# Expert stage: output-bias accumulation moved from the next tile's preparation into the current tile's late experts

A Trainium2 kernel in raw Bass, reviewed for correctness before it was run.

## The reference

~~~python
import numpy as np
import jax
import jax.numpy as jnp
def _softmax(x, axis=-1):
    return jax.nn.softmax(x, axis=axis)
def _gelu(x):
    return jax.nn.gelu(x, approximate=True)
def _silu(x):
    return jax.nn.silu(x)
def _sigmoid(x):
    return jax.nn.sigmoid(x)
def _layernorm(x, axis=-1, eps=1e-05):
    m = jnp.mean(x, axis=axis, keepdims=True)
    v = jnp.var(x, axis=axis, keepdims=True)
    return (x - m) / jnp.sqrt(v + eps)
def _scatter_add(tgt, idx, src, axis=0):
    return tgt.at[idx].add(src)
def _segment_sum(src, seg, n):
    return jax.ops.segment_sum(src, seg, n)
kernel_name = 'mk_gps_d1_gnn_r8_ccc980'
def setup_inputs(seed: int=0):
    np.random.seed(seed)
    _w = jnp.asarray
    def _rec_inputs():
        import jax
        import jax.numpy as jnp
        _gk = jax.random.key(seed)
        x = -0.0003713 + 1 * jax.random.normal(jax.random.fold_in(_gk, 1), (6250, 256), jnp.float32)
        src = jax.random.randint(jax.random.fold_in(_gk, 2), (200000,), 0, 6250, jnp.int32)
        dst = jnp.minimum((6250 * jax.random.uniform(jax.random.fold_in(_gk, 3), (200000,)) ** 2.0).astype(jnp.int32), 49999)
        _o = jnp.argsort(dst, stable=True)
        src = src[_o]
        dst = dst[_o]
        return (x, src, dst)
    x, src, dst = _rec_inputs()
    def _L0_gnn_setup():
        import jax, jax.numpy as jnp
        import numpy as np
        N_NODES = 6250
        N_EDGES = 100000
        IN_DIM = 256
        N_HEADS = 4
        HEAD_DIM = 64
        NEG_SLOPE = 0.2
        def _gat_conv(x, edge_index, W, att_src, att_dst):
            n = x.shape[0]
            loops = jnp.arange(n, dtype=edge_index.dtype)
            src = jnp.concatenate([edge_index[0], loops])
            dst = jnp.concatenate([edge_index[1], loops])
            xp = (x @ W).reshape(n, N_HEADS, HEAD_DIM)
            a_src = jnp.einsum('nhc,hc->nh', xp, att_src)
            a_dst = jnp.einsum('nhc,hc->nh', xp, att_dst)
            e = jax.nn.leaky_relu(a_src[src] + a_dst[dst], NEG_SLOPE)
            e_max = jax.ops.segment_max(e, dst, num_segments=n)
            e_exp = jnp.exp(e - e_max[dst])
            denom = jax.ops.segment_sum(e_exp, dst, num_segments=n)
            alpha = e_exp / denom[dst]
            out = jax.ops.segment_sum(alpha[:, :, None] * xp[src], dst, num_segments=n)
            return out.reshape(n, N_HEADS * HEAD_DIM)
        key = jax.random.key(seed)
        k1, k2, k3, k4, k5 = jax.random.split(key, 5)
        x = jax.random.normal(k1, (N_NODES, IN_DIM), dtype=jnp.float32)
        edge_index = jax.random.randint(k2, (2, N_EDGES), 0, N_NODES, dtype=jnp.int64)
        w_scale = (2.0 / (IN_DIM + N_HEADS * HEAD_DIM)) ** 0.5
        W = jax.random.normal(k3, (IN_DIM, N_HEADS * HEAD_DIM), dtype=jnp.float32) * w_scale
        a_scale = (2.0 / (1 + HEAD_DIM)) ** 0.5
        att_src = jax.random.normal(k4, (N_HEADS, HEAD_DIM), dtype=jnp.float32) * a_scale
        att_dst = jax.random.normal(k5, (N_HEADS, HEAD_DIM), dtype=jnp.float32) * a_scale
        return {'x': x, 'edge_index': edge_index, 'W': W, 'att_src': att_src, 'att_dst': att_dst}
    _L0_gnn_all = _L0_gnn_setup()
    _L0_gnn_in = {k: v for k, v in _L0_gnn_all.items() if k in ('W', 'att_src', 'att_dst')}
    del _L0_gnn_all
    def _L0_mix_setup():
        import math
        import jax, jax.numpy as jnp
        import numpy as np
        EPS_DIV = 1e-07
        EPS_NORM = 1e-12
        def _l2_normalize(x, axis):
            n = jnp.sqrt(jnp.sum(x * x, axis=axis, keepdims=True))
            return x / jnp.maximum(n, EPS_NORM)
        key = jax.random.key(seed)
        ks = jax.random.split(key, 5)
        b, N, C = (8, 512, 256)
        x = jax.random.normal(ks[0], (b, N, C), dtype=jnp.float32)
        W_qkv = jax.random.normal(ks[1], (C, 3 * C), dtype=jnp.float32) * (1.0 / math.sqrt(C))
        b_qkv = jax.random.normal(ks[2], (3 * C,), dtype=jnp.float32) * 0.02
        W_out = jax.random.normal(ks[3], (C, C), dtype=jnp.float32) * (1.0 / math.sqrt(C))
        b_out = jax.random.normal(ks[4], (C,), dtype=jnp.float32) * 0.02
        return {'x': x, 'W_qkv': W_qkv, 'b_qkv': b_qkv, 'W_out': W_out, 'b_out': b_out}
    _L0_mix_all = _L0_mix_setup()
    _L0_mix_in = {k: v for k, v in _L0_mix_all.items() if k in ('W_qkv', 'b_qkv', 'W_out', 'b_out')}
    del _L0_mix_all
    def _L0_ffn_setup():
        import jax, jax.numpy as jnp
        import numpy as np
        BN_EPS = 0.001
        def _bn(h, g, b, m, v):
            return g * (h - m) * jax.lax.rsqrt(v + BN_EPS) + b
        key = jax.random.key(seed)
        ks = jax.random.split(key, 8)
        B, F, Df = (256, 64, 256)
        E, H, D = (8, 256, 256)
        s1 = 1.0 / np.sqrt(Df)
        s2 = 1.0 / np.sqrt(H)
        return {'x': jax.random.normal(ks[0], (B, F, Df), jnp.float32), 'Wr': jax.random.normal(ks[1], (Df, E), jnp.float32) * s1, 'br': jnp.zeros((E,), jnp.float32), 'W1': jax.random.normal(ks[2], (E, Df, H), jnp.float32) * s1, 'b1': jnp.zeros((E, H), jnp.float32), 'g1': jnp.ones((E, H), jnp.float32), 'be1': jnp.zeros((E, H), jnp.float32), 'm1': jnp.zeros((E, H), jnp.float32), 'v1': jnp.ones((E, H), jnp.float32), 'W2': jax.random.normal(ks[3], (E, H, H), jnp.float32) * s2, 'b2': jnp.zeros((E, H), jnp.float32), 'g2': jnp.ones((E, H), jnp.float32), 'be2': jnp.zeros((E, H), jnp.float32), 'm2': jnp.zeros((E, H), jnp.float32), 'v2': jnp.ones((E, H), jnp.float32), 'Wo': jax.random.normal(ks[4], (E, H, D), jnp.float32) * s2, 'bo': jnp.zeros((E, D), jnp.float32)}
    _L0_ffn_all = _L0_ffn_setup()
    _L0_ffn_in = {k: v for k, v in _L0_ffn_all.items() if k in ('Wr', 'br', 'W1', 'b1', 'g1', 'be1', 'm1', 'v1', 'W2', 'b2', 'g2', 'be2', 'm2', 'v2', 'Wo', 'bo')}
    del _L0_ffn_all
    return {'x': x, 'src': src, 'dst': dst, 'L0_gnn_W': _L0_gnn_in['W'], 'L0_gnn_att_src': _L0_gnn_in['att_src'], 'L0_gnn_att_dst': _L0_gnn_in['att_dst'], 'L0_mix_W_qkv': _L0_mix_in['W_qkv'], 'L0_mix_b_qkv': _L0_mix_in['b_qkv'], 'L0_mix_W_out': _L0_mix_in['W_out'], 'L0_mix_b_out': _L0_mix_in['b_out'], 'L0_ffn_Wr': _L0_ffn_in['Wr'], 'L0_ffn_br': _L0_ffn_in['br'], 'L0_ffn_W1': _L0_ffn_in['W1'], 'L0_ffn_b1': _L0_ffn_in['b1'], 'L0_ffn_g1': _L0_ffn_in['g1'], 'L0_ffn_be1': _L0_ffn_in['be1'], 'L0_ffn_m1': _L0_ffn_in['m1'], 'L0_ffn_v1': _L0_ffn_in['v1'], 'L0_ffn_W2': _L0_ffn_in['W2'], 'L0_ffn_b2': _L0_ffn_in['b2'], 'L0_ffn_g2': _L0_ffn_in['g2'], 'L0_ffn_be2': _L0_ffn_in['be2'], 'L0_ffn_m2': _L0_ffn_in['m2'], 'L0_ffn_v2': _L0_ffn_in['v2'], 'L0_ffn_Wo': _L0_ffn_in['Wo'], 'L0_ffn_bo': _L0_ffn_in['bo']}
def reference(x, src, dst, L0_gnn_W, L0_gnn_att_src, L0_gnn_att_dst, L0_mix_W_qkv, L0_mix_b_qkv, L0_mix_W_out, L0_mix_b_out, L0_ffn_Wr, L0_ffn_br, L0_ffn_W1, L0_ffn_b1, L0_ffn_g1, L0_ffn_be1, L0_ffn_m1, L0_ffn_v1, L0_ffn_W2, L0_ffn_b2, L0_ffn_g2, L0_ffn_be2, L0_ffn_m2, L0_ffn_v2, L0_ffn_Wo, L0_ffn_bo):
    import jax
    import jax.numpy as jnp
    def _L0_gnn_ref(x, edge_index, W, att_src, att_dst):
        import jax, jax.numpy as jnp
        import numpy as np
        N_NODES = 6250
        N_EDGES = 100000
        IN_DIM = 256
        N_HEADS = 4
        HEAD_DIM = 64
        NEG_SLOPE = 0.2
        def _gat_conv(x, edge_index, W, att_src, att_dst):
            n = x.shape[0]
            loops = jnp.arange(n, dtype=edge_index.dtype)
            src = jnp.concatenate([edge_index[0], loops])
            dst = jnp.concatenate([edge_index[1], loops])
            xp = (x @ W).reshape(n, N_HEADS, HEAD_DIM)
            a_src = jnp.einsum('nhc,hc->nh', xp, att_src)
            a_dst = jnp.einsum('nhc,hc->nh', xp, att_dst)
            e = jax.nn.leaky_relu(a_src[src] + a_dst[dst], NEG_SLOPE)
            e_max = jax.ops.segment_max(e, dst, num_segments=n)
            e_exp = jnp.exp(e - e_max[dst])
            denom = jax.ops.segment_sum(e_exp, dst, num_segments=n)
            alpha = e_exp / denom[dst]
            out = jax.ops.segment_sum(alpha[:, :, None] * xp[src], dst, num_segments=n)
            return out.reshape(n, N_HEADS * HEAD_DIM)
        y = _gat_conv(x, edge_index, W, att_src, att_dst)
        return jax.nn.relu(y)
    def _L0_mix_ref(x, W_qkv, b_qkv, W_out, b_out):
        import math
        import jax, jax.numpy as jnp
        import numpy as np
        EPS_DIV = 1e-07
        EPS_NORM = 1e-12
        def _l2_normalize(x, axis):
            n = jnp.sqrt(jnp.sum(x * x, axis=axis, keepdims=True))
            return x / jnp.maximum(n, EPS_NORM)
        b, N, C = x.shape
        qkv = x @ W_qkv + b_qkv
        q, k, v = jnp.split(qkv, 3, axis=2)
        q = q - jnp.mean(q, axis=2, keepdims=True)
        k = k - jnp.mean(k, axis=2, keepdims=True)
        q2 = q * q
        k2 = k * k
        q2s = jnp.sum(q2, axis=2, keepdims=True)
        k2s = jnp.sum(k2, axis=2, keepdims=True)
        k2 = _l2_normalize(k2 / (k2s + EPS_DIV), axis=-2)
        q2 = _l2_normalize(q2 / (q2s + EPS_DIV), axis=-1)
        kv = jnp.einsum('bnc,bnd->bcd', k2, v)
        t2 = jnp.einsum('bnc,bcd->bnd', q2, kv) / math.sqrt(N)
        attn = v + t2
        return attn @ W_out + b_out
    def _L0_ffn_ref(x, Wr, br, W1, b1, g1, be1, m1, v1, W2, b2, g2, be2, m2, v2, Wo, bo):
        import jax, jax.numpy as jnp
        import numpy as np
        BN_EPS = 0.001
        def _bn(h, g, b, m, v):
            return g * (h - m) * jax.lax.rsqrt(v + BN_EPS) + b
        feat = jnp.mean(x, axis=0)
        w = jax.nn.softmax(feat @ Wr + br, axis=-1)
        h = jnp.einsum('bfd,edh->bfeh', x, W1) + b1
        h = jax.nn.relu(_bn(h, g1, be1, m1, v1))
        h = jnp.einsum('bfeh,ehk->bfek', h, W2) + b2
        h = jax.nn.relu(_bn(h, g2, be2, m2, v2))
        y = jnp.einsum('bfeh,ehd->bfed', h, Wo) + bo
        return jnp.einsum('bfed,fe->bfd', y, w)
    edge_index = jnp.stack([src, dst])
    xn = _layernorm(x, axis=-1)
    x = x + _L0_gnn_ref(xn, edge_index, L0_gnn_W, L0_gnn_att_src, L0_gnn_att_dst) + _L0_mix_ref(xn[None], L0_mix_W_qkv, L0_mix_b_qkv, L0_mix_W_out, L0_mix_b_out)[0]
    x = x + _L0_ffn_ref(_layernorm(x, axis=-1)[None], L0_ffn_Wr, L0_ffn_br, L0_ffn_W1, L0_ffn_b1, L0_ffn_g1, L0_ffn_be1, L0_ffn_m1, L0_ffn_v1, L0_ffn_W2, L0_ffn_b2, L0_ffn_g2, L0_ffn_be2, L0_ffn_m2, L0_ffn_v2, L0_ffn_Wo, L0_ffn_bo)[0]
    return x
_drawn_inputs = setup_inputs
def setup_inputs(seed=0):
    import zlib
    import numpy as np
    out = dict(_drawn_inputs(seed))
    spreads = {'L0_ffn_br': (0.0, 0.318),
     'L0_ffn_b1': (0.0, 0.449),
     'L0_ffn_g1': (1.0, 0.2),
     'L0_ffn_be1': (0.0, 0.455),
     'L0_ffn_m1': (0.0, 0.442),
     'L0_ffn_v1': (1.0, 0.6),
     'L0_ffn_b2': (0.0, 0.32),
     'L0_ffn_g2': (1.0, 0.2),
     'L0_ffn_be2': (0.0, 0.336),
     'L0_ffn_m2': (0.0, 0.332),
     'L0_ffn_v2': (1.0, 0.6),
     'L0_ffn_bo': (0.0, 0.1)}
    factors = {'L0_mix_b_out': 4.111}
    for name, (base, spread) in spreads.items():
        noise = np.random.default_rng([zlib.crc32(name.encode()), seed]).standard_normal(out[name].shape)
        drawn = base * np.exp(spread * noise) if base else spread * noise
        out[name] = jnp.asarray(drawn.astype(out[name].dtype))
    for name, factor in factors.items():
        out[name] = (out[name] * factor).astype(out[name].dtype)
    return out
~~~

## The kernel before

This version passed the check below.

Parts that the change does not touch are left out, as marked.

~~~python
from contextlib import ExitStack
import numpy as np
import concourse.bass as bass
from concourse import mybir
ALU = mybir.AluOpType
ACT = mybir.ActivationFunctionType
AX = mybir.AxisListType.X
F32 = mybir.dt.float32
BF16 = mybir.dt.bfloat16
I32 = mybir.dt.int32
P = 128
N, D = 6250, 256
HEADS, HD = 4, 64
NB = -(-N // P)
NPAD = NB * P
EDGES = 200000
CH = 4
GE = CH * P
NG = -(-EDGES // GE)
NX = NB - 1
SV = 8
NS = -(-(NG + NX) // SV)
NVT = 448
TT = NVT * CH // P
LROWS = NVT + 1
NODST = 7000
BIG = 1.0e34
HC = HD + 1
RW = HEADS * HC
TW = RW + HEADS
MW = 2 * D + 2
E, LN_EPS, BN_EPS, DIV_EPS, NORM_EPS = 8, 1e-5, 1e-3, 1e-7, 1e-12
IB = 7
NI = NB // IB
IN_ = IB * P
HN = IN_ // 2
SLOPE = 0.2
ONE = 1
C_ID, C_IOTA, C_VALID, C_GLAST, C_THR, C_W = 0, P, 2 * P, 2 * P + NB, 2 * P + NB + 1, 2 * P + NB + 2
# ... lines 40 to 53 left out
class Mem:
# ... lines 55 to 57 left out
    def sb(self, name, shape, dt=F32):
        return self.ctx.enter_context(self.nc.sbuf_tensor(name, shape, dt))
    def ps(self, name, shape, dt=F32):
        return self.ctx.enter_context(self.nc.psum_tensor(name, shape, dt))
    def sem(self, name):
        Mem.sems.append(self.nc.alloc_semaphore(name=name))
# ... lines 64 to 97 left out
def edge_lists(nc, io, dr, K, W):
    with ExitStack() as ctx:
# ... lines 100 to 127 left out
        with nc.Block() as block:
# ... lines 129 to 150 left out
            def _(pool):
                pool.wait_ge(idx_ready, ONE + 1)
                for k, name in enumerate(("src", "dst")):
                    pool.indirect_dma_start(xrows[:, k, :], None, io[name],
                                            bass.IndirectOffsetOnAxis(ap=gidx[:, 0:1], axis=0)).then_inc(gathered, 16)
            @block.tensor
# ... lines 157 to 173 left out
            def _(dve):
# ... lines 175 to 178 left out
                dve.tensor_copy(base[0:1, 0:NG], first_i[:]).then_inc(firsts_f, 1)
                link(dve.tensor_scalar(first_i[:], first_i[:], 7, None, ALU.arith_shift_right))
                link(dve.tensor_copy(blkf[0:1, 0:NG], first_i[:]))
                dve.wait_ge(consts_in, 32)
                link(dve.tensor_copy(blkf[0:1, NG:NG + NX], row[0:1, NG:NG + NX]))
                link(dve.tensor_copy(K.cstb[:], K.cst[:, 0:2 * P]))
                dve.wait_ge(first_bc, ONE + 1)
                link(dve.tensor_scalar(below[:], ps_row[:, 0:NG], K.cst[:, C_THR:C_THR + 1], None, ALU.is_lt))
                link(dve.tensor_reduce(cnt[:, 0:1], below[:], AX, ALU.add))
                link(dve.tensor_scalar(cnt[:, 1:2], cnt[:, 0:1], -1.0, 0.0, ALU.add, ALU.max))
                link(dve.tensor_scalar(cnt[:, 2:3], cnt[:, 0:1], 0.0, -1.0e6, ALU.is_equal, ALU.mult))
                dve.tensor_copy(gidx[:], cnt[:, 1:2]).then_inc(idx_ready, 1)
                dve.wait_ge(pen_t, ONE + 1)
                link(dve.tensor_scalar(base[:], blkf[:], float(P), None, ALU.mult))
                link(dve.tensor_tensor(base[0:1, NG:NG + NX], base[0:1, NG:NG + NX], ps_pen[0:1, 1:1 + NX], ALU.add))
                link(dve.memset(brk[:], 0.0))
# ... lines 195 to 234 left out
def weights(nc, K, W):
    with ExitStack() as ctx:
# ... lines 237 to 248 left out
        with nc.Block() as block:
# ... lines 250 to 275 left out
            def _(dve):
# ... lines 277 to 284 left out
                for i in range(2):
                    link(dve.tensor_reduce(mean[:, 3 * i:3 * i + 2], wqkv[:, :, i * D:(i + 1) * D], AX, ALU.add))
                    link(dve.tensor_reduce(mean[:, 3 * i + 2:3 * i + 3], bqkv[:, i * D:(i + 1) * D], AX, ALU.add))
                link(dve.tensor_scalar(mean[:], mean[:], 1.0 / D, None, ALU.mult))
                for i, (w, b) in enumerate(((K.wq, K.bq), (K.wk, K.bk))):
                    for kh in range(2):
                        link(dve.tensor_scalar(w[:, kh, :], wqkv[:, kh, i * D:(i + 1) * D],
                                               mean[:, 3 * i + kh:3 * i + kh + 1], None, ALU.subtract))
                    link(dve.tensor_scalar(b[:], bqkv[:, i * D:(i + 1) * D],
                                           mean[:, 3 * i + 2:3 * i + 3], None, ALU.subtract))
                dve.engine_nop().then_inc(bq_ready, 1)
                dve.tensor_copy(bvr[:], bc(bvc[:], 2, P)).then_inc(bvr_ready, 1)
                link(dve.tensor_scalar(bnp[:, 8:10, :], bnp[:, 8:10, :], BN_EPS, None, ALU.add))
                dve.engine_nop().then_inc(var_ready, 1)
                dve.wait_ge(std_ready, ONE + 1)
# ... lines 300 to 314 left out
def project(nc, io, dr, K):
    with ExitStack() as ctx:
# ... lines 317 to 347 left out
        def pipeline(eng, front, back):
# ... lines 349 to 351 left out
            with eng.Fori(0, NI // 2) as i:
                for q in range(2):
                    t = lambda c, q=q, i=i: i * (2 * c) + q * c
                    u = lambda c, i=i: i * c
                    back(q, t, u, (1 - q, lambda c, t=t: t(c) + c, lambda c, q=q, i=i: i * c + q * c))
            back(0, lambda c: (NI - 1) * c, lambda c: (NI // 2) * c, None)
        m.start_counts([(s, 16) for s in xnt_stored + rows_stored])
        with nc.Block() as block:
# ... lines 360 to 390 left out
            def _(pool):
                pool.memset(k_acc[:], 0.0).then_inc(added, 1)
                pool.memset(kk_acc[:], 0.0).then_inc(added, 1)
                def back(q, t, u, ahead):
# ... lines 395 to 398 left out
                    pool.tensor_tensor(kk_acc[:], kk_acc[:], kk7[:], ALU.add).then_inc(added, 1)
                pipeline(pool, lambda q, t, u: None, back)
            @block.tensor
            def _(pe):
# ... lines 403 to 445 left out
            def _(act):
# ... lines 447 to 449 left out
                def back(q, t, u, ahead):
# ... lines 451 to 464 left out
                    for j in range(IB):
                        act.wait_ge(kn_d, ONE + t(IB) + (j + 1))
                        act.activation(kk7[:, j, :], k7[:, j, :], ACT.Square).then_inc(kk_d, 1)
                        if j == 0 and ahead:
                            front(*ahead)
                pipeline(act, front, back)
# ... lines 471 to 473 left out
            def _(dve):
# ... lines 475 to 482 left out
                def variance(q, t, u):
# ... lines 484 to 487 left out
                    dve.wait_ge(aggr_d, ONE + t(IB) + IB)
                    dve.tensor_scalar(var[:, 0, :].unsqueeze(2), mv[:, :, 1:2], LN_EPS, None, ALU.add).then_inc(var_d, 1)
                def norm(q, t, u):
                    dve.wait_ge(std_d, ONE + t(1) + 1)
# ... lines 492 to 507 left out
                def back(q, t, u, ahead):
# ... lines 509 to 518 left out
                    dve.wait_ge(k2_d, ONE + t(IB) + IB)
                    dve.tensor_scalar(ks7[:, 1, :], ks7[:, 0, :], DIV_EPS, None, ALU.add).then_inc(r1_d, 1)
                    dve.wait_ge(r1_d, ONE + t(1) + 1)
                    dve.reciprocal(ks7[:, 2, :], ks7[:, 1, :]).then_inc(r2_d, 1)
# ... lines 523 to 525 left out
                    for j in range(IB):
                        dve.tensor_scalar(k7[:, j, :], k7[:, j, :], ks7[:, 1, j:j + 1], None, ALU.mult).then_inc(kn_d, 1)
                    if ahead:
                        norm(*ahead)
# ... lines 530 to 550 left out
                for mh in range(2):
                    link(dve.scalar_tensor_tensor(K.kvw[:, mh, 0:D], K.bvw[:], ssb[:, mh:mh + 1], ps_p[mh][:, 0:D],
                                                  ALU.mult, ALU.add))
                    link(dve.tensor_scalar(K.kvw[:, mh, 0:D], K.kvw[:, mh, 0:D], ssb[:, 6 + mh:7 + mh], None, ALU.mult))
def attend(nc, dr, K):
    with ExitStack() as ctx:
# ... lines 557 to 580 left out
        NM = 3 * HEADS + 1
# ... lines 582 to 601 left out
        YV = CH - 1
# ... lines 603 to 612 left out
        with nc.Block() as block:
            @block.gpsimd
            def _(pool):
                def body(q, i, n):
                    pool.wait_ge(idx_d, ONE + n(1) + 1)
                    for v in range(SV):
# ... lines 619 to 621 left out
                        for j in range(CH):
                            c = v * CH + j
                            pool.indirect_dma_start(
                                xg[q][:, v, j, :], None, dr["table"],
                                bass.IndirectOffsetOnAxis(ap=idx[q][:, c:c + 1], axis=0)).then_inc(got[q][v], 16)
                steps(pool, body)
# ... lines 628 to 759 left out
            def _(dve):
# ... lines 761 to 772 left out
                def body(q, i, n):
# ... lines 774 to 802 left out
                    settle(dve, settled)
                    if not isinstance(i, int):
                        dve.tensor_copy(idx[q][:], K.ix[:, bass.ds(n(SV * CH) + 2 * SV * CH, SV * CH)]).then_inc(idx_d, 1)
                    build(1, *nxt)
# ... lines 807 to 827 left out
                    def save(v):
                        dve.wait_ge(saved, ONE + n(SV) + v)
                        dve.tensor_scalar(K.state[:, bass.ds(blk[v], 1), 0:HEADS].rearrange("p o s -> p s o"),
                                          hv(st, SN)[:, :, v:v + 1], 1.0, None, ALU.mult).then_inc(saved, 1)
                    dve.tensor_tensor(zz[:, 1, :], st[:, SN:SN + flat], st[:, S2:S2 + flat], ALU.add).then_inc(z1_d, 1)
                    dve.tensor_tensor(zz[:, 0, :], st[:, SN - 1:SN - 1 + flat], brk, ALU.add).then_inc(old1, 1)
# ... lines 834 to 852 left out
                    build(2, *nxt)
                    dve.wait_ge(look_d, ONE + n(1) + 1)
                    lk = ps_l[:, 0:SV * CH * 2 * HEADS].rearrange("p (v j s) -> p v j s", j=CH, s=2 * HEADS)
                    scv = sc[:].rearrange("p (v j h) -> p v j h", j=CH, h=HEADS)
                    dve.wait_ge(w_d, ONE + n(1))
                    dve.tensor_tensor(scv, xg[q][:, :, :, RW:TW], lk[:, :, :, HEADS:2 * HEADS], ALU.add).then_inc(s1_d, 1)
                    dve.wait_ge(s1_d, ONE + n(1) + 1)
                    dve.scalar_tensor_tensor(sc[:], sc[:], SLOPE, sc[:], ALU.mult, ALU.max).then_inc(s2_d, 1)
                    dve.wait_ge(s2_d, ONE + n(1) + 1)
                    dve.tensor_tensor(scv, scv, lk[:, :, :, 0:HEADS], ALU.subtract).then_inc(s3_d, 1)
                    dve.wait_ge(s3_d, ONE + n(1) + 1)
                    dve.tensor_scalar(sc[:], sc[:], 0.0, None, ALU.min).then_inc(s4_d, 1)
                    dve.wait_ge(w_d, ONE + n(1) + 1)
                    dve.wait_ge(fo_d, ONE + n(1) + 1)
                    for v in range(SV + 1):
                        if v < SV:
                            dve.wait_ge(py_d, ONE + n(SV) + max(v - 1, 0))
                            dve.tensor_tensor(y[v % 2][:, 0:YV].rearrange("p j (h c) -> p j h c", c=HC),
                                              xg[q][:, v, 0:YV, 0:RW].rearrange("p j (h c) -> p j h c", c=HC),
                                              bc(w[:, v * CH:v * CH + YV, :], 3, HC), ALU.mult).then_inc(y_d, 1)
                        if v == 1:
                            build(3, *nxt)
                            build(0, *nxt)
                        if v > 0:
                            scale(v - 1, blk[v - 1], n)
                            add_up(v - 1, blk[v - 1], n)
                def split(k, src, n):
                    part = [pair[:, t, k * HEADS:(k + 1) * HEADS, :].rearrange("p h v -> p (h v)") for t in range(3)]
                    rest, done = pair_rest[:, k, :], 8 if k == 0 else 4
                    yield dve.tensor_copy(part[0], src).then_inc(pp_d, 1)
                    dve.wait_ge(pp_d, ONE + n(8) + (done - 3))
                    yield dve.tensor_tensor(rest, src, part[0], ALU.subtract).then_inc(pp_d, 1)
                    dve.wait_ge(pp_d, ONE + n(8) + (done - 2))
                    yield dve.tensor_copy(part[1], rest).then_inc(pp_d, 1)
                    dve.wait_ge(pp_d, ONE + n(8) + (done - 1))
                    yield dve.tensor_tensor(part[2], rest, part[1], ALU.subtract).then_inc(pp_d, 1)
                def sums(blk):
                    return K.acc[:, bass.ds(blk, 1), :].rearrange("p o (h c) -> p (o h) c", c=HC)
                def scale(v, blk, n):
                    dve.wait_ge(acc_d, ONE + n(SV) + v)
                    dve.tensor_tensor(sums(blk), sums(blk), bc(hv(fo, 0)[:, :, v], 2, HC), ALU.mult).then_inc(sc_d, 1)
                def add_up(v, blk, n):
                    dve.wait_ge(sc_d, ONE + n(SV) + (v + 1))
                    dve.wait_ge(py_d, ONE + n(SV) + (v + 1))
                    dve.tensor_tensor(sums(blk), sums(blk), ps_y[v % 2][:, 0:RW].rearrange("p (h c) -> p h c", c=HC), ALU.add).then_inc(acc_d, 1)
                steps(dve, body)
def experts(nc, io, dr, K):
    with ExitStack() as ctx:
        m = Mem(nc, ctx)
        w1 = m.sb("w1", [P, 2, E, D])
        w2 = m.sb("w2", [P, 2, E, D])
        wo = m.sb("wo", [P, 2, E, D])
        h1 = m.sb("h1", [P, 2, IN_])
        h2 = m.sb("h2", [P, 2, IN_])
        zt = [m.sb(f"zt{q}", [P, 2, IN_]) for q in range(2)]
        yb = [m.sb(f"yb{q}", [P, IB, D]) for q in range(2)]
        x7 = m.sb("x7e", [P, IB, D])
        q7 = m.sb("q7", [P, IB, D])
        t7 = m.sb("t7", [P, IB, MW])
        bo = m.sb("bo", [P, E, D])
        wts = [m.sb(f"wts{q}", [P, IB, E]) for q in range(2)]
        lg = m.sb("lg", [P, IB, E])
        small = m.sb("small", [P, 10, IB])
        den = m.sb("den", [P, IB, HEADS])
        stats = m.sb("stats_e", [P, IB, 6])
        mv = m.sb("mv_e", [P, IB, 2])
        ps_h = [m.ps(f"ps_h{i}", [P, 512]) for i in range(4)]
        ps_y = [m.ps(f"ps_ye{i}", [P, 512]) for i in range(2)]
        ps_n = [m.ps(f"ps_n{i}", [P, 512]) for i in range(2)]
        w_in = [m.sem(f"experts_in{e}") for e in range(E)]
        bo_in, x_in, mix_in, out_d = m.sem("bo_in"), m.sem("x_in_e"), m.sem("mix_in"), m.sem("out_stored")
        names = """node_products node_reads hidden_products hidden_done expert_products expert_added
            q_small1 q_small2 q_root q_small3 q_small4 q_small5 q_small6
            mix_scaled z_based z_const den_done gat_done z_done stats_done_e aggr_done_e var_done_e std_done_e
            rstd_done_e zn_done zt_done lg_done lg_max lg_less lg_exp lg_sum lg_rec wts_done biased settled_e stored"""
        S = {k: m.count("s_" + k) for k in names.split()}
        HALF = (IB + 1) // 2
        NPR = 2 * IB
        HB = 8
        def stages(eng, node, expert):
            for k in range(7):
                node(k, 0, lambda c: 0, None)
            def iteration(q, t, more):
                for e in range(E):
                    expert(e, q, t)
                    if more and e < 7:
                        node(e, 1 - q, lambda c: t(c) + c, t)
            with eng.Fori(0, NI // 2) as i:
                for q in range(2):
                    iteration(q, lambda c, q=q, i=i: i * (2 * c) + q * c, True)
            iteration(0, lambda c: (NI - 1) * c, False)
        m.start_counts(((S["hidden_done"], 4),))
        with nc.Block() as block:
            @block.sync
            def _(sp):
                def node(k, q, t, before):
                    if k == 0:
                        if before:
                            sp.wait_ge(S["z_done"], ONE + t(IB))
                            settle(sp, S["settled_e"])
                            sp.wait_ge(S["node_products"], ONE + t(NPR))
                            settle(sp, S["settled_e"])
                        sp.dma_start(t7[:], dr["mix"][bass.ds(t(IN_), IN_), :].rearrange("(j p) c -> p j c", p=P)).then_inc(mix_in, 16)
                        sp.dma_start(x7[:], io["x"][bass.ds(t(IN_), IN_), :].rearrange("(j p) c -> p j c", p=P)).then_inc(x_in, 16)
                        if not before:
                            sp.dma_start(bo[:].rearrange("p e d -> p (e d)"),
                                         io["b_o"].rearrange("e d -> (e d)").partition_broadcast(P)).then_inc(bo_in, 16)
                            for e in range(E):
                                for dst, name in ((w1, "w1"), (w2, "w2"), (wo, "wo")):
                                    sp.dma_start(dst[:, :, e, :], io[name][:, :, e, :]).then_inc(w_in[e], 16)
                def expert(e, q, t):
                    if e == E - 1:
                        sp.wait_ge(S["expert_added"], ONE + t(E * IB) + E * IB)
                        sp.dma_start(io["out"][bass.ds(t(IN_), IN_), :].rearrange("(j p) c -> p j c", p=P), yb[q][:]).then_inc(out_d, 16)
                        sp.wait_ge(out_d, t(16) + 16)
                        sp.sem_inc(S["stored"], 1)
                stages(sp, node, expert)
                sp.wait_ge(out_d, 16 * NI)
            @block.tensor
            def _(pe):
                ident = K.cst[:, C_ID:C_ID + P]
                def node(k, q, t, before):
                    if k not in (3, 4):
                        return
                    for j in range(IB):
                        f = (k - 3) * IB + j
                        bank = ps_n[f % 2]
                        pe.wait_ge(S["node_reads"], ONE + t(NPR) + (f if j == 0 else f - 1))
                        if k == 3:
                            pe.wait_ge(S["zn_done"], ONE + t(IB) + (j + 1))
                            for kh in range(2):
                                mm = pe.transpose(bank[:, kh * P:(kh + 1) * P], x7[:, j, kh * P:(kh + 1) * P], ident)
                        else:
                            for kh in range(2):
                                mm = pe.matmul(bank[:, 0:E], zt[q][:, kh, j * P:(j + 1) * P], K.wr[:, kh, :], start=(kh == 0), stop=(kh == 1))
                        mm.then_inc(S["node_products"], 1)
                def expert(e, q, t):
                    if e == 0:
                        pe.wait_ge(S["node_reads"], ONE + t(NPR) + NPR)
                    pe.wait_ge(w_in[e], 48)
                    done = t(E * HB) + (e * HB)
                    for layer in range(2):
                        wl, src = ((w1, zt[q]), (w2, h1))[layer]
                        for half in range(2):
                            for mh in range(2):
                                g = layer * 4 + half * 2 + mh
                                pe.wait_ge(S["hidden_done"], ONE + done + (g + 1))
                                if layer == 1 and mh == 0:
                                    pe.wait_ge(S["hidden_done"], ONE + done + (4 + half * 2 + 2))
                                for kh in range(2):
                                    mm = pe.matmul(ps_h[g % 4][:, 0:HN], wl[:, kh, e, mh * P:(mh + 1) * P],
                                                   src[:, kh, half * HN:(half + 1) * HN], start=(kh == 0), stop=(kh == 1))
                                mm.then_inc(S["hidden_products"], 1)
                    for j in range(IB):
                        if j in (0, HN // P):
                            pe.wait_ge(S["hidden_done"], ONE + done + (4 + 6 + (2 if j else 0)))
                        pe.wait_ge(S["expert_added"], ONE + t(E * IB) + (e * IB + max(j - 1, 0)))
                        for kh in range(2):
                            mm = pe.matmul(ps_y[j % 2][:, 0:D], h2[:, kh, j * P:(j + 1) * P], wo[:, kh, e, :],
                                           start=(kh == 0), stop=(kh == 1))
                        mm.then_inc(S["expert_products"], 1)
                stages(pe, node, expert)
            @block.scalar
            def _(act):
                def product(k, j, t):
                    act.wait_ge(S["node_products"], ONE + t(NPR) + ((k - 3) * IB + j + 1))
                def node(k, q, t, before):
                    if k == 0:
                        act.wait_ge(mix_in, t(16) + 16)
                        act.activation(small[:, 2, :].unsqueeze(2), t7[:, :, D + 1:D + 2], ACT.Sqrt).then_inc(S["q_root"], 1)
                    elif k == 3:
                        act.wait_ge(S["var_done_e"], ONE + t(1) + 1)
                        act.activation(small[:, 9, :], small[:, 8, :], ACT.Sqrt).then_inc(S["std_done_e"], 1)
                        for j in range(IB):
                            product(k, j, t)
                            act.copy(zt[q][:, :, j * P:(j + 1) * P], ps_n[((k - 3) * IB + j) % 2][:, 0:D].rearrange("p (k n) -> p k n", n=P)).then_inc(S["node_reads"], 1)
                    elif k == 4:
                        act.wait_ge(S["lg_less"], ONE + t(1) + 1)
                        act.activation(lg[:], lg[:], ACT.Exp).then_inc(S["lg_exp"], 1)
                def expert(e, q, t):
                    done = t(E * HB) + (e * HB)
                    for layer in range(2):
                        for half in range(2):
                            for mh in range(2):
                                g = layer * 4 + half * 2 + mh
                                act.wait_ge(S["hidden_products"], ONE + done + (g + 1))
                                c = 2 * e + mh
                                act.activation((h1, h2)[layer][:, mh, half * HN:(half + 1) * HN], ps_h[g % 4][:, 0:HN],
                                               ACT.Relu, bias=K.bnb[:, layer, c:c + 1], scale=K.bns[:, layer, c:c + 1])\
                                   .then_inc(S["hidden_done"], 1)
                stages(act, node, expert)
            @block.vector
            def _(dve):
                def product(k, j, t):
                    dve.wait_ge(S["node_products"], ONE + t(NPR) + ((k - 3) * IB + j + 1))
                def bank(k, j):
                    return ps_n[((k - 3) * IB + j) % 2]
                def step(name, t, ins):
                    ins.then_inc(S[name], 1)
                    dve.wait_ge(S[name], ONE + t(1) + 1)
                def node(k, q, t, before):
                    at = bass.ds(t(IB), IB)
                    if k == 0:
                        dve.wait_ge(mix_in, t(16) + 16)
                        step("q_small1", t, dve.tensor_scalar(small[:, 3, :].unsqueeze(2), t7[:, :, D:D + 1], DIV_EPS, None, ALU.add))
                        step("q_small2", t, dve.reciprocal(small[:, 4, :], small[:, 3, :]))
                        dve.wait_ge(S["q_root"], ONE + t(1) + 1)
                        step("q_small3", t, dve.tensor_tensor(small[:, 5, :], small[:, 2, :], small[:, 4, :], ALU.mult))
                        step("q_small4", t, dve.tensor_scalar(small[:, 6, :], small[:, 5, :], NORM_EPS, None, ALU.max))
                        step("q_small5", t, dve.reciprocal(small[:, 7, :], small[:, 6, :]))
                        step("q_small6", t, dve.tensor_tensor(small[:, 5, :], small[:, 7, :], small[:, 4, :], ALU.mult))
                    elif k in (1, 2):
                        if k == 1:
                            dve.wait_ge(x_in, t(16) + 16)
                            if before:
                                dve.wait_ge(S["stored"], ONE + before(1))
                            step("den_done", t, dve.reciprocal(den[:].unsqueeze(3), K.acc[:, at, :].rearrange("p j (h c) -> p j h c", c=HC)[:, :, :, HD:HC]))
                        for j in range(HALF) if k == 1 else range(HALF, IB):
                            dve.tensor_tensor(yb[q][:, j, :], t7[:, j, D + 2:MW], x7[:, j, :], ALU.add).then_inc(S["z_based"], 1)
                            dve.scalar_tensor_tensor(t7[:, j, 0:D], t7[:, j, 0:D], small[:, 5, j:j + 1], K.cb[:],
                                                     ALU.mult, ALU.add).then_inc(S["mix_scaled"], 1)
                            a = K.acc[:, bass.ds(t(IB) + j, 1), :]
                            dve.tensor_tensor(q7[:, j, :].rearrange("p (h c) -> p h c", c=HD),
                                              a.rearrange("p o (h c) -> p (o h) c", c=HC)[:, :, 0:HD],
                                              bc(den[:, j, :], 2, HD), ALU.mult).then_inc(S["gat_done"], 1)
                            dve.wait_ge(S["z_based"], ONE + t(IB) + (j + 1))
                            dve.wait_ge(S["mix_scaled"], ONE + t(IB) + (j + 1))
                            dve.tensor_tensor(yb[q][:, j, :], yb[q][:, j, :], t7[:, j, 0:D], ALU.add).then_inc(S["z_const"], 1)
                            dve.wait_ge(S["gat_done"], ONE + t(IB) + (j + 1))
                            dve.wait_ge(S["z_const"], ONE + t(IB) + (j + 1))
                            dve.scalar_tensor_tensor(yb[q][:, j, :], q7[:, j, :], 0.0, yb[q][:, j, :], ALU.max, ALU.add).then_inc(S["z_done"], 1)
                            if j > 0:
                                dve.bn_stats(stats[:, j - 1, :], yb[q][:, j - 1, :]).then_inc(S["stats_done_e"], 1)
                        if k == 1:
                            return
                        dve.wait_ge(S["z_done"], ONE + t(IB) + IB)
                        dve.bn_stats(stats[:, IB - 1, :], yb[q][:, IB - 1, :]).then_inc(S["stats_done_e"], 1)
                        dve.wait_ge(S["stats_done_e"], ONE + t(IB) + IB)
                        settle(dve, S["settled_e"])
                        for j in range(IB):
                            dve.bn_aggr(mv[:, j, :], stats[:, j, :]).then_inc(S["aggr_done_e"], 1)
                        dve.wait_ge(S["aggr_done_e"], ONE + t(IB) + IB)
                        dve.tensor_scalar(small[:, 8, :].unsqueeze(2), mv[:, :, 1:2], LN_EPS, None, ALU.add).then_inc(S["var_done_e"], 1)
                    elif k == 3:
                        dve.wait_ge(S["std_done_e"], ONE + t(1) + 1)
                        step("rstd_done_e", t, dve.reciprocal(small[:, 9, :], small[:, 9, :]))
                        for j in range(IB):
                            dve.tensor_scalar(x7[:, j, :], yb[q][:, j, :], mv[:, j, 0:1], small[:, 9, j:j + 1],
                                              ALU.subtract, ALU.mult).then_inc(S["zn_done"], 1)
                    elif k == 4:
                        for j in range(IB):
                            product(k, j, t)
                            dve.tensor_tensor(lg[:, j, :], bank(k, j)[:, 0:E], K.br[:], ALU.add).then_inc(S["node_reads"], 1)
                        dve.wait_ge(S["node_reads"], ONE + t(NPR) + (k - 2) * IB)
                        step("lg_max", t, dve.tensor_reduce(small[:, 3, :], lg[:], AX, ALU.max))
                        dve.tensor_tensor(lg[:], lg[:], bc(small[:, 3, :], 2, E), ALU.subtract).then_inc(S["lg_less"], 1)
                        dve.wait_ge(S["lg_exp"], ONE + t(1) + 1)
                        step("lg_sum", t, dve.tensor_reduce(small[:, 4, :], lg[:], AX, ALU.add))
                        step("lg_rec", t, dve.reciprocal(small[:, 6, :], small[:, 4, :]))
                        dve.tensor_tensor(wts[q][:], lg[:], bc(small[:, 6, :], 2, E), ALU.mult).then_inc(S["wts_done"], 1)
                    elif k in (5, 6):
                        if k == 5:
                            if not before:
                                dve.wait_ge(bo_in, 16)
                            dve.wait_ge(S["wts_done"], ONE + t(1) + 1)
                        for e in range(E // 2) if k == 5 else range(E // 2, E):
                            dve.wait_ge(S["biased"], ONE + t(E * IB) + e * IB)
                            for j in range(IB):
                                dve.scalar_tensor_tensor(yb[q][:, j, :], bo[:, e, :], wts[q][:, j, e:e + 1], yb[q][:, j, :],
                                                         ALU.mult, ALU.add).then_inc(S["biased"], 1)
                def expert(e, q, t):
                    if e == 0:
                        dve.wait_ge(S["biased"], ONE + t(E * IB) + E * IB)
                    dve.wait_ge(S["expert_added"], ONE + t(E * IB) + e * IB)
                    for j in range(IB):
                        dve.wait_ge(S["expert_products"], ONE + t(E * IB) + (e * IB + j + 1))
                        dve.scalar_tensor_tensor(yb[q][:, j, :], ps_y[j % 2][:, 0:D], wts[q][:, j, e:e + 1], yb[q][:, j, :],
                                                 ALU.mult, ALU.add).then_inc(S["expert_added"], 1)
                stages(dve, node, expert)
def graph_layer(nc, io):
    with ExitStack() as ctx:
        m = Mem(nc, ctx)
        Mem.sems = []
        dr = {"src": nc.dram_tensor("list_src", [LROWS, GE], I32).ap(),
              "dst": nc.dram_tensor("list_dst", [LROWS, GE], I32).ap(),
              "table": nc.dram_tensor("edge_table", [NPAD, TW], F32).ap(),
              "xnt": nc.dram_tensor("xn_turned", [NS, P, D], F32).ap(),
              "mix": nc.dram_tensor("mix_rows", [NS * P, MW], F32).ap()}
        class K:
            cst = m.sb("cst", [P, C_W])
            cstb = m.sb("cstb", [P, 2 * P], BF16)
            acc = m.sb("acc", [P, NB, RW])
            state = m.sb("state", [P, NB, 2 * HEADS])
            wq, wvo = (m.sb(n, [P, 2, D]) for n in ("wq", "wvo"))
            kvw = m.sb("kvw", [P, 2, D + 1])
            bqc, cb = m.sb("bqc", [P, 2]), m.sb("cb", [P, D])
            bns, bnb = (m.sb(n, [P, 2, 2 * E]) for n in ("bns", "bnb"))
            wr, br = m.sb("wr", [P, 2, E]), m.sb("br", [P, E])
        with ExitStack() as lists:
            ml = Mem(nc, lists)
            K.rel = ml.sb("rel", [P, NVT * CH], BF16)
            K.last = ml.sb("last", [P, NVT * CH], BF16)
            K.ix = ml.sb("ix", [P, NVT * CH], I32)
            K.brk = ml.sb("brk", [P, NVT // SV, HEADS, SV], BF16)
            K.blk = ml.sb("blk", [1, NVT // 4], I32)
            with ExitStack() as early:
                me = Mem(nc, early)
                K.wcat = me.sb("wcat", [P, 2, D + 2 * HEADS])
                K.wk, K.bq, K.bk, K.bvw = me.sb("wk", [P, 2, D]), me.sb("bq", [P, D]), me.sb("bk", [P, D]), me.sb("bvw", [P, D])
                with ExitStack() as given:
                    W = Given(Mem(nc, given), io, K)
                    edge_lists(nc, io, dr, K, W)
                    weights(nc, K, W)
                project(nc, io, dr, K)
            Mem.clear(nc)
            attend(nc, dr, K)
        experts(nc, io, dr, K)
def kernel(**inputs):
    import concourse.bacc as bacc
    from concourse.bass_utils import run_bass_kernel_spmd as run
    a = {k: np.asarray(v) for k, v in inputs.items()}
    def rows(w):
        return np.ascontiguousarray(w.reshape(2, P, -1).transpose(1, 0, 2))
    def expert_rows(w):
        return np.ascontiguousarray(w.reshape(E, 2, P, D).transpose(2, 1, 0, 3))
    def channels(v):
        return v.reshape(E, 2, P).transpose(2, 0, 1).reshape(P, 2 * E)
    def edges(v, fill):
        out = np.full(LROWS * GE, fill, v.dtype)
        out[:EDGES] = v
        return out.reshape(LROWS, GE)
    x = np.zeros((NPAD, D), a["x"].dtype)
    x[:N] = a["x"]
    cst = np.zeros((P, C_W), np.float32)
    cst[:, C_ID:C_ID + P] = np.eye(P)
    cst[:, C_IOTA:C_IOTA + P] = np.arange(P)
    cst[:, C_VALID:C_VALID + NB] = np.arange(NB) * P + np.arange(P)[:, None] < N
    cst[:, C_GLAST] = np.arange(P) % CH == CH - 1
    cst[:, C_THR] = np.arange(P) * P
    cst_row = np.zeros((1, NVT), np.float32)
    cst_row[0, NG:NG + NX] = np.arange(1, NB)
    f = {k: a["L0_ffn_" + k] for k in ("b1", "g1", "be1", "m1", "v1", "b2", "g2", "be2", "m2", "v2")}
    given = {
        "x": x, "src": edges(a["src"], 0), "dst": edges(a["dst"], NODST), "cst": cst, "cst_row": cst_row,
        "firsts": np.ascontiguousarray(a["dst"][::GE].reshape(1, NG)),
        "w_gat": rows(a["L0_gnn_W"]), "att_src": a["L0_gnn_att_src"].reshape(D), "att_dst": a["L0_gnn_att_dst"].reshape(D),
        "w_qkv": rows(a["L0_mix_W_qkv"]), "b_qkv": a["L0_mix_b_qkv"],
        "bv_col": np.ascontiguousarray(a["L0_mix_b_qkv"][2 * D:].reshape(2, P).T),
        "w_out": rows(a["L0_mix_W_out"]), "b_out": a["L0_mix_b_out"],
        "w_r": rows(a["L0_ffn_Wr"]), "b_r": a["L0_ffn_br"], "b_o": a["L0_ffn_bo"],
        "w1": expert_rows(a["L0_ffn_W1"]), "w2": expert_rows(a["L0_ffn_W2"]), "wo": expert_rows(a["L0_ffn_Wo"]),
        "bn": np.stack([channels(f[n + i]) for n in ("b", "g", "be", "m", "v") for i in "12"], axis=1),
    }
    nc = bacc.Bacc("TRN2", target_bir_lowering=False, num_devices=1)
    io = {k: nc.dram_tensor(f"in_{k}", v.shape, mybir.dt.from_np(v.dtype), kind="ExternalInput").ap()
          for k, v in given.items()}
    io["out"] = nc.dram_tensor("out_x", (NPAD, D), F32, kind="ExternalOutput").ap()
# ... lines 1210 to 1213 left out
~~~

## The change

The pass that adds the eight weighted output biases to `yb` used to run as node steps 5 and 6 while the previous tile's experts were running, and in the prologue for the first tile. Now the prologue and the look-ahead stop after step 4, the router weights. Each tile adds its own biases after its experts 5 and 6. The vector engine's first expert therefore no longer waits for the bias pass, and the waits on `biased`, `expert_added` and `z_done` are re-cut so that the accumulation into `yb` stays in one chain.

~~~diff
--- before.py
+++ after.py
@@ -929,15 +929,17 @@
         HALF = (IB + 1) // 2
         NPR = 2 * IB
         HB = 8
         def stages(eng, node, expert):
-            for k in range(7):
+            for k in range(5):
                 node(k, 0, lambda c: 0, None)
             def iteration(q, t, more):
                 for e in range(E):
                     expert(e, q, t)
-                    if more and e < 7:
+                    if more and e < 5:
                         node(e, 1 - q, lambda c: t(c) + c, t)
+                    if e in (5, 6):
+                        node(e, q, t, None)
             with eng.Fori(0, NI // 2) as i:
                 for q in range(2):
                     iteration(q, lambda c, q=q, i=i: i * (2 * c) + q * c, True)
             iteration(0, lambda c: (NI - 1) * c, False)
@@ -1111,19 +1113,21 @@
                         step("lg_rec", t, dve.reciprocal(small[:, 6, :], small[:, 4, :]))
                         dve.tensor_tensor(wts[q][:], lg[:], bc(small[:, 6, :], 2, E), ALU.mult).then_inc(S["wts_done"], 1)
                     elif k in (5, 6):
                         if k == 5:
-                            if not before:
-                                dve.wait_ge(bo_in, 16)
+                            dve.wait_ge(bo_in, 16)
                             dve.wait_ge(S["wts_done"], ONE + t(1) + 1)
+                        dve.wait_ge(S["expert_added"], ONE + t(E * IB) + (k + 1) * IB)
                         for e in range(E // 2) if k == 5 else range(E // 2, E):
                             dve.wait_ge(S["biased"], ONE + t(E * IB) + e * IB)
                             for j in range(IB):
                                 dve.scalar_tensor_tensor(yb[q][:, j, :], bo[:, e, :], wts[q][:, j, e:e + 1], yb[q][:, j, :],
                                                          ALU.mult, ALU.add).then_inc(S["biased"], 1)
                 def expert(e, q, t):
                     if e == 0:
-                        dve.wait_ge(S["biased"], ONE + t(E * IB) + E * IB)
+                        dve.wait_ge(S["z_done"], ONE + t(IB) + IB)
+                    elif e > 5:
+                        dve.wait_ge(S["biased"], ONE + t(E * IB) + (e - 5) * (E // 2) * IB)
                     dve.wait_ge(S["expert_added"], ONE + t(E * IB) + e * IB)
                     for j in range(IB):
                         dve.wait_ge(S["expert_products"], ONE + t(E * IB) + (e * IB + j + 1))
                         dve.scalar_tensor_tensor(yb[q][:, j, :], ps_y[j % 2][:, 0:D], wts[q][:, j, e:e + 1], yb[q][:, j, :],
~~~

## The check

The check is the build for the chip, then a run in the instruction-level simulator with its race detector on. The run must end, and the outputs must be finite and agree with the reference within bounds. The ways it can end:

A. it passes
B. a data race: two accesses to the same memory (SBUF, PSUM or DRAM) that nothing orders, a PSUM bank conflict among them
C. a semaphore race: a wait that different increments can meet, or an increment or clear that is not ordered with a wait and can change what the wait sees
D. deadlock or hang: instructions wait on each other for ever, whether the build finds the cycle, the simulator stops, or the run times out
E. NaN or inf turns up in an output or on the way
F. wrong values: finite, but they differ from the reference by more than the check allows
G. a read of memory that was never written or still holds another tile's data, or an access out of bounds
H. the build refuses the kernel: no space, an operand or instruction that the hardware rules do not allow, or a check of the builder such as low-precision accumulation
I. the chip stops the program with an error

## The review, before the run

**Control flow.** SP acts only on k == 0, PE only on k of 3 and 4, and ACT only on 0, 3 and 4. The new `node(e, q, t, None)` calls therefore emit code on DVE alone. The order on the other engines is unchanged. Node 5 and node 6 wait on nothing that PE or ACT produce late, so no new cycle appears.

**Counts, tile t (E*IB = 56).**
- Node 5 waits `expert_added` for 56t+42, which is experts 0 to 5. Node 6 waits for 56t+49. Both match the DVE increments issued by then.
- The `biased` waits in node 5 run from 56t to 56t+21, and in node 6 from 56t+28 to 56t+49. Expert 6 waits for 56t+28 and expert 7 for 56t+56. All are reached.
- The last tile (`more` false) still runs both nodes.
- `wts_done` in node 5 may already be one ahead, because node 4 of the next tile has run. A `>=` wait on one engine's own increments accepts that.

**`yb[q]`.**
- The chain z → experts 0–5 → half the biases → expert 6 → the other half → expert 7 is guarded at every link.
- Expert 0 has `z_done` for 7t+7.
- The normalisation's read of `yb` in step 3 is ordered through `zn_done`, PE and `node_products`.
- The output DMA waits for 56t+56 of `expert_added`, and expert 7 itself waited for all the biases.
- Reuse of the buffer is still behind `stored`.

**`bo`.** `bo_in` gets one increment of 16 and is now awaited on every trip. That is safe.

**PSUM.** The `ps_y`, `ps_h` and `ps_n` pacing is untouched.

**`wts[q]`.** This place deserves the least trust. It is written as the last DVE instruction of node 4: `dve.tensor_tensor(wts[q][:], lg[:], ...).then_inc(S["wts_done"], 1)`. Every expert reads it as the per-partition scalar `wts[q][:, j, e:e + 1]`.

Before the change, node 5 ran `dve.wait_ge(S["wts_done"], ONE + t(1) + 1)` ahead of expert 0, and the `biased` wait followed it. That wait now sits behind expert 5. Expert 0 waits only on `z_done`, `expert_added` and `expert_products`.

For t ≥ 1, `expert_added` at ONE+56t is raised by expert 7 of the previous tile. DVE issues that after the `wts` write, so in-order completion covers the write. The old code already relied on such an argument: `bn_stats` of j-1 waits only on later DVE results.

For t = 0 nothing covers it:
- `z_done` at ONE+7 comes from step 2, before the write.
- `expert_added` at ONE is the start value.
- `expert_products` at ONE+1 comes from PE, which needs `node_reads` (the `lg` writes of step 4), the weights, `zt` and ACT's `hidden_done`.
- ACT's chain reaches back to `lg_less` and the exponential, still before the `wts` write.
- No DVE instruction stands between the write and the first expert's read.

So the first trip holds a read-after-write on one engine with no semaphore between. The Trainium skill, VectorE page, says the pipeline drain does not make this safe and measured a [P,1] scalar operand read stale. The rest of the kernel guards such dependences with its own waits (`step`, `link`). The values would probably be right in simulation. A detector that follows ordering rather than timing should still report SBUF `wts0`.

**Other hazards.** `lg` and `small` are reused only after several later DVE waits. Shapes are unchanged. The changed summation order is harmless in fp32.

The main route to a pass is a detector that treats adjacent instructions on one engine as ordered, or some ordering implied by loop entry.

Chances: A 15%, B 78%, C 2%, D 2%, E 0.5%, F 1%, G 0.5%, H 0.5%, I 0.5%.

Forecast: B

## The result

The version failed with a data race.

~~~text
RaceCondition: Single-core race (core 0)
READ(wts0) without proper synchronization with prior op WRITE(wts0) which is DVE instruction #4887, but this READ is only synchronized with DVE instructions through #4886.
Prior Instruction I-7571 : DVE TensorTensor wait:S[s_lg_rec]>=2 out=[dt.float32@wts0_set:[[56, 128], [1, 56]]] in=[dt.float32@lg_set:[[56, 128], [1, 56]], dt.float32@small_set+42:[[70, 128], [1, 7], [0, 8]]] op=AluOpType.mult  update:S[s_wts_done]++1
Current Instruction I-7590 : DVE TensorScalarPtr wait:S[s_expert_products]>=R[DVE_tmp_7587] out=[dt.float32@yb0_set:[[1792, 128], [1, 256]]] in=[dt.float32@ps_ye0_set:[[512, 128], [1, 256]], dt.float32@wts0_set:[[56, 128], [1, 1]], dt.float32@yb0_set:[[1792, 128], [1, 256]]] op0=AluOpType.mult reverse0=False op1=AluOpType.add reverse1=False apply_transpose=False is_tensor_scalar_addr=False is_scalar_tensor_tensor=True is_tensor_tensor_scan=False negate_second_output=False  update:S[s_expert_added]++1
~~~

## The repair

A later version passed the same check. Against the failing version:

~~~diff
--- before.py
+++ after.py
@@ -1119,18 +1119,19 @@
                         dve.wait_ge(S["expert_added"], ONE + t(E * IB) + (k + 1) * IB)
                         for e in range(E // 2) if k == 5 else range(E // 2, E):
                             dve.wait_ge(S["biased"], ONE + t(E * IB) + e * IB)
                             for j in range(IB):
                                 dve.scalar_tensor_tensor(yb[q][:, j, :], bo[:, e, :], wts[q][:, j, e:e + 1], yb[q][:, j, :],
                                                          ALU.mult, ALU.add).then_inc(S["biased"], 1)
                 def expert(e, q, t):
                     if e == 0:
                         dve.wait_ge(S["z_done"], ONE + t(IB) + IB)
+                        dve.wait_ge(S["wts_done"], ONE + t(1) + 1)
                     elif e > 5:
                         dve.wait_ge(S["biased"], ONE + t(E * IB) + (e - 5) * (E // 2) * IB)
                     dve.wait_ge(S["expert_added"], ONE + t(E * IB) + e * IB)
                     for j in range(IB):
                         dve.wait_ge(S["expert_products"], ONE + t(E * IB) + (e * IB + j + 1))
                         dve.scalar_tensor_tensor(yb[q][:, j, :], ps_y[j % 2][:, 0:D], wts[q][:, j, e:e + 1], yb[q][:, j, :],
                                                  ALU.mult, ALU.add).then_inc(S["expert_added"], 1)
                 stages(dve, node, expert)
 def graph_layer(nc, io):
~~~

## Why

**The fault.** The router weights of a tile are written by the last instruction of node step 4:

`dve.tensor_tensor(wts[q][:], lg[:], bc(small[:, 6, :], 2, E), ALU.mult).then_inc(S["wts_done"], 1)`

Every expert reads them as the scalar `wts[q][:, j, e:e + 1]`. The only wait on `wts_done` stands in node step 5.

Before the change, step 5 of a tile always preceded that tile's expert 0. For the first tile it ran in the prologue (`for k in range(7)`), and expert 0 then also waited for all the biases. The change ends the prologue at `for k in range(5)` and moves step 5 behind the tile's expert 5. It also replaces expert 0's wait on `biased` with `dve.wait_ge(S["z_done"], ONE + t(IB) + IB)`. Experts 0 to 5 of a tile are left with no wait for that tile's increment of `wts_done` ahead of them.

**How the message arises.** The writer waits for `S[s_lg_rec]>=2`, an immediate: ONE + 0 + 1, so it is the prologue's step 4. The reader waits on a register, so it is in the loop. Its operands `yb0`, `ps_ye0` and `wts0` carry no offset, which makes it expert 0, j = 0, q = 0. The pair is the prologue's write and the first trip's first read.

On that trip expert 0's waits give this:
- `z_done` at ONE + 7 was raised in step 2.
- `expert_added` at ONE is the start value.
- `expert_products` at ONE + 1 comes from PE. PE depends on DVE through `node_reads`, raised by the `lg` additions of step 4. Through ACT's program order and `hidden_done`, it also depends on `lg_less`. Both precede the write.

The latest DVE result waited for is then the one the writer itself waited on, the reciprocal counted by `lg_rec`. It is the DVE instruction just before the write in code order. That fits "only synchronized with DVE instructions through #4886" when the write is #4887. The tool does not name #4886, so that identification is inferred.

**Later tiles.** For tile t ≥ 1, expert 0 waits for 56t increments of `expert_added`. Those include the previous tile's expert 7, issued on DVE after the `wts` write. The report's form, "through" an instruction number, suggests that a wait on a later DVE result covers earlier ones. So does the passing version: `bn_stats` reads row j-1 of `yb` after waiting only on results for row j, which DVE issued later. No run isolates those tiles.

**The repair.** One line removes the fault, under `if e == 0`:

`dve.wait_ge(S["wts_done"], ONE + t(1) + 1)`

When DVE reaches expert 0 of tile t, it has issued step 4 for tiles 0 to t and no further, so `wts_done` can have had at most t + 1 increments. The wait can be met only once this tile's write has completed. All later experts follow on the same engine. This is a cure: the read now waits for the writer's own completion, and the added wait is the whole diff. The older wait in step 5 stays and is then redundant by the code, though a version without it was not run.

The evidence does not settle whether the failing version's values were right, since the detector ended that run.

## On a chip

No semaphore orders the read after the write on a chip, and the Trainium skill's VectorE page measured a [P,1] scalar operand read stale when the next Vector instruction used it with no semaphore between. Here the read also waits for `expert_products`, which needs six Relu activations that ACT issues after the exponential, while DVE needs only three small operations to finish the weights. By the code the right bytes would probably be read, through timing alone; no run on a chip is shown.

## The review in hindsight

The review was right, and named the very buffer and trip. The deciding step was to take each wait of expert 0 with t = 0 put in and ask which DVE result it stood for: `z_done` from step 2, `expert_added` at its start value, and `expert_products` reaching back only to step 4 before the write. It also kept t ≥ 1 apart, where `expert_added` includes a later DVE instruction, so the finding was narrowed to the first trip, which is the pair the tool reported. No real flaw shows. Its remark that the values would probably be right stays untested.

## What to carry to other kernels

When a block of code is moved, list every wait inside it and ask which other instructions relied on standing behind those waits. Then look again at those instructions with the first trip's numbers, because a cumulative count that covers a hazard on later trips may be only its start value on the first. A write and a read on one Vector queue still need a wait or an explicit drain between them, and a wait on another engine's product orders the two only if that chain goes back to the completion of the write or of a later compute instruction on the same queue.
